# A change to a kernel

A Trainium2 kernel in raw Bass for eight cores. Each change is traced through the code before it is run; then its result is given, and at the end why.

## The kernel

This version passes the check below. Parts that the changes do not touch are left out, as marked.

~~~python
import concourse.bass as bass
from concourse import mybir
from contextlib import ExitStack
F32 = mybir.dt.float32
F16 = mybir.dt.float16
I32 = mybir.dt.int32
ALU = mybir.AluOpType
ACT = mybir.ActivationFunctionType
AX = mybir.AxisListType
CORES = 8
P = 128
E = 256
HALVES = E // P
HEADS, DH, MEM = 4, 32, 4
NB = 3
CH = 256
TPC = CH // P
LN_EPS = 1e-5
NORM_MIN = 1e-12
ROOT_E = float(E) ** 0.5
W_SCALE = 2.0 ** 9
H_SCALE = 2.0 ** 10
GATE_SCALE = W_SCALE * H_SCALE
# ... lines 24 to 26 left out
COLS_X = SEGMENTS + 2
# ... lines 28 to 32 left out
def token_phase(nc, keep, args):
    (x, txt, bases, w_spline, b_spline, w_base, b_base, w_qkv, mem_k, mem_v, w_out, b_out, g_out, g_pre,
     w_ih, w_hh, b_ih, b_hh) = args
    rows, xr_words, xr, hid, ident, ones = [keep[k] for k in ("rows", "xr_words", "xr", "hid", "ident", "ones")]
    wih, whh = keep["wih"], keep["whh"]
# ... lines 38 to 44 stand in the diff
    AHEAD = 3
    assert N * WC == T
    with ExitStack() as ctx:
        def sb(name, shape, dt=F32):
            return ctx.enter_context(nc.sbuf_tensor(name, shape, dt))
        def sem(name):
            return ctx.enter_context(nc.semaphore(name))
        wsp = sb("wsp", [P, 2, NB, HALVES, E], F16)
        wba = sb("wba", [P, HALVES, E])
        wqkv = sb("wqkv", [P, 2, HALVES, 3 * P], F16)
        wo = sb("wo", [P, E])
        hbase = sb("hbase", [P, HALVES, NB])
        gpre = sb("gpre", [P, HALVES])
        bias_rows = sb("bias_rows", [1, 2, E])
        tok_bias = sb("tok_bias", [P, E])
        bo = sb("bo", [P, E])
        go = sb("go", [P, E])
        mk = sb("mk", [P, MEM])
        mv = sb("mv", [MEM, P])
# ... lines 64 to 67 left out
        hh_bias = sb("hh_bias", [1, 8 * P])
# ... lines 69 to 72 left out
        kmx = sb("kmx", [P, C + 1])
# ... lines 74 to 80 left out
        cw = sb("cw", [P, E])
        cwg = sb("cwg", [P, E])
        xc = [sb(f"xc{i}", [P, HALVES, CH]) for i in range(2)]
        spl = sb("spl", [P, NB, HALVES, CH])
        spl_parts = [sb(f"spl_parts{i}", [P, 2, NB, HALVES, CH], F16) for i in range(2)]
        slu = [sb(f"slu{i}", [P, HALVES, CH]) for i in range(2)]
        un = [sb(f"un{i}", [P, TPC, E]) for i in range(2)]
# ... lines 88 to 100 left out
        qmax = sb("qmax", [P, TPC * HEADS])
        qsum = sb("qsum", [P, TPC * HEADS])
# ... lines 103 to 109 left out
        bank = [ctx.enter_context(nc.psum_tensor(f"bank{i}", [P, 512], F32)) for i in range(8)]
        p_tok = bank[0:2]
        p_uT, p_k, p_q, p_v, p_qT, p_c = bank[2:8]
# ... lines 113 to 116 left out
        squares = sb("squares", [P, WIDE, E])
        wun_both = sb("wun_both", [P, 2, WIDE, E])
        wun = [wun_both[:, 0], wun_both[:, 1]]
        wsp32 = wun_both[:].rearrange("p a t e -> p (a t e)")[:, 0:NB * HALVES * E]\
            .rearrange("p (j h e) -> p j h e", j=NB, h=HALVES)
        wqkv32 = squares[:].rearrange("p t e -> p (t e)")[:, 0:HALVES * 3 * P].rearrange("p (h c) -> p h c", h=HALVES)
        gate_bias = squares[0:1].rearrange("o t e -> o (t e)")
        wlast = ekT_both[:].rearrange("p a t d -> p (a t d)")
        qT_all, kT_all = hid[:, 0, :], hid[:, 1, :]
# ... lines 126 to 136 stand in the diff
        mem_trs = sem("mem_trs")
        x_in = [sem("x_in0"), sem("x_in1")]
        txt_in = sem("txt_in")
        tanh_ready = sem("tanh_ready")
# ... lines 141 to 148 stand in the diff
        h_taken = sem("h_taken")
        stat_a = sem("stat_a")
        stat_b = sem("stat_b")
        roots_in = sem("roots_in")
        roots = sem("roots")
# ... lines 154 to 197 left out
        last_out = sem("last_out")
        bias_sum = sem("bias_sum")
        bias_in = sem("bias_in")
        parts = sem("parts")
        PARTS = ((1, 0), (0, 0), (0, 1))
        SPLINES = (NB - 1, *range(NB - 1))
        POOL_NB = NB - 1
        def chunk(c, width=CH):
            return slice(c * width, (c + 1) * width)
        def tiles(c, per=TPC):
            return slice(c * per, (c + 1) * per)
        LSEG = T // SEGMENTS
        KSEG = WC // LSEG
        assert KSEG * LSEG == WC
# ... lines 212 to 214 left out
            return p_w[:].rearrange("p (k l) -> p l k", l=LSEG)
        block = ctx.enter_context(nc.Block())
        @block.sync
        def _(sp):
            def load_x(k):
# ... lines 220 to 248 stand in the diff
                        .then_inc(bias_in, 16)
        @block.gpsimd
        def _(pool):
            pool.memset(expo[:, 0, :], -0.5).then_inc(consts, 1)
            pool.memset(expo[:, 1, :], 0.5).then_inc(consts, 1)
            pool.memset(eps2[:, 0, :], LN_EPS).then_inc(consts, 1)
            pool.memset(eps2[:, 1, :], 0.0).then_inc(consts, 1)
            pool.memset(ident[:], 0.0).then_inc(consts, 1)
            pool.memset(ones[:], 1.0).then_inc(consts, 1)
            pool.memset(head_mask[:], 0.0).then_inc(consts, 1)
            pool.memset(root_expo[:], -0.5).then_inc(consts, 1)
            pool.memset(w_row[:], W_SCALE).then_inc(consts, 1)
            pool.memset(ones16[:], 1.0).then_inc(consts, 1)
            pool.wait_ge(consts, 10)
            pool.affine_select(out=ident[:], in_=ident[:], compare_op=ALU.not_equal, fill=1.0, base=0,
                               pattern=[[-1, P]], channel_multiplier=1).then_inc(consts, 1)
            for h in range(HEADS):
# ... lines 266 to 283 stand in the diff
                if step == 0:
                    ins = pool.tensor_scalar(src[:, 1::4, :], src[:, 1::4, :], 0.5, None, ALU.mult)
                elif step <= 2:
                    ins = pool.tensor_scalar(src[:, half], src[:, half], W_SCALE, None, ALU.mult)
                elif step <= 4:
                    ins = pool.tensor_copy(dst[:, 0, k, half], src[:, half])
                else:
                    ins = pool.tensor_tensor(dst[:, 1, k], src, dst[:, 0, k], ALU.subtract)
                ins.then_inc(parts, 1)
            def splines_low(k):
                reach(pool, tok_psum, k - 1)
                for n, j in enumerate(SPLINES):
                    if n > 0:
# ... lines 297 to 305 stand in the diff
                for t in range(TPC):
# ... lines 307 to 317 stand in the diff
            for i in range(2):
                pool.memset(wun[i][:, :, E - 1:E], 1.0).then_inc(pad_set, 1)
            pool.memset(xr[:, :, :, :, 0:1], 0.0).then_inc(pad_set, 1)
            for j in range(-2, N):
                if j >= 0:
# ... lines 323 to 326 left out
                    pool.tensor_tensor(wshift[j % 2][:], wminus[j % 2][:], wrstd[j % 2][:], ALU.mult).then_inc(wshift_ready, 1)
                if j + 2 < N:
                    k = j + 2
                    pool.wait_ge(sq_ready, k + 1)
                    pool.tensor_scalar(sumsq[k % 3][:], sumsq[k % 3][:], NORM_MIN * NORM_MIN, None, ALU.max)\
                        .then_inc(rn_step, 1)
                    pool.wait_ge(rn_step, k + 1)
                    reach(pool, h1_ready, k - 1)
# ... lines 335 to 342 stand in the diff
                act.activation(unT[:, 0], p_uT[:], ACT.Copy).then_inc(uhi_ready, 1)
            def splines(k, c):
                act.wait_ge(x_in[k % 2], 16 * (k // 2 + 1))
                reach(act, tok_psum, k - 1)
                reach(act, silu_ready, k)
                act.activation(slu[k % 2][:], xc[k % 2][:], ACT.Tanh, scale=0.5).then_inc(tanh_ready, 1)
                for n, j in enumerate(SPLINES):
                    reach(act, *((spl_low, k) if n == 0 else (low_pool, k * POOL_NB)))
                    for h in range(HALVES):
                        for dst in (spl[:, j, h, :], spl_parts[k % 2][:, 0, j, h, :]):
                            ins = act.activation(dst, xc[k % 2][:, h, :], ACT.Tanh, scale=hbase[:, h, j:j + 1])
# ... lines 354 to 364 stand in the diff
            def keys_exp(j):
                act.activation(kT_all[:, chunk(j, WC)], kT_all[:, chunk(j, WC)], ACT.Exp, bias=kneg[:, 0:1],
                               accum_out=zparts[:, j:j + 1]).then_inc(ek_ready, 1)
# ... lines 368 to 374 stand in the diff
                    act.activation(mem_e[:], mk[:], ACT.Exp, bias=kneg[:, 0:1], accum_out=zparts[:, N:N + 1])\
                        .then_inc(mem_exp, 1)
                    keys_exp(0)
                if i >= 3:
                    queries_kept(i - 3)
                if 0 <= i - 2 < C:
                    c = i - 2
                    if c < C - 1:
                        keys(c)
                    act.wait_ge(v_psum, c + 1)
                    act.activation(v_all[:, tiles(ORDER[c]), :].rearrange("p t d -> p (t d)"), p_v[:, 0:CH], ACT.Copy,
# ... lines 386 to 393 stand in the diff
                keys_exp(j)
            queries_kept(C - 1)
            act.wait_ge(cT_psum, 1)
            act.activation(cT[:], p_c[:, 0:P], ACT.Copy).then_inc(cT_ready, 1)
            act.wait_ge(pad_set, 3)
            for j in range(-AHEAD, N + 1):
                if 0 <= j < N:
# ... lines 401 to 403 left out
                    for t in range(WIDE):
                        ins = act.activation(wun[j % 2][:, t, 0:E - 1], rows[:, j * WIDE + t, 0:E - 1], ACT.Identity,
# ... lines 406 to 408 left out
                if k < N:
# ... lines 410 to 412 left out
                    for t in range(WIDE):
                        ins = act.activation(squares[:, t, :], p_y[t // 2][:, chunk(t % 2, E)], ACT.Square,
                                             accum_out=sumsq[k % 3][:, t:t + 1])
                    ins.then_inc(sq_ready, 1)
                if j >= 1:
                    act.wait_ge(wT_psum, j)
                    for h in range(HALVES):
                        ins = act.activation(xr_cols(0, h, j - 1), by_segment(p_wT[(j - 1) % 2][h]), ACT.Copy, scale=H_SCALE)
                    ins.then_inc(xhi_ready, 1)
        @block.tensor
        def _(pe):
            pe.wait_ge(consts, 11 + HEADS)
            def tokens(k, t):
                out, tok = p_tok[k % 2][:, chunk(t, E)], chunk(t, P)
                if t == 0:
                    pe.wait_ge(silu_ready, k + 1)
                for h in range(HALVES):
                    pe.matmul(out, slu[k % 2][:, h, tok], wba[:, h, :], start=(h == 0), stop=False)
                products = [(j, h, wp, sp) for j in SPLINES[:1] for wp, sp in PARTS for h in range(HALVES)]
# ... lines 432 to 438 stand in the diff
                        elif (wp, sp) == PARTS[2]:
                            pe.wait_ge(low_pool, k * POOL_NB + SPLINES.index(j))
                    mm = pe.matmul(out, spl_parts[k % 2][:, sp, j, h, tok], wsp[:, wp, j, h, :], start=False,
                                   stop=((j, h, wp, sp) == products[-1]))
                return mm
            def turned_queries(c):
                pe.wait_ge(qn_ready, c + 1)
                reach(pe, qT_ready, c)
                for t in range(TPC):
# ... lines 448 to 458 stand in the diff
                    for h in range(HALVES):
                        for t in range(TPC):
                            mm = pe.transpose(p_uT[:, h * CH + t * P:h * CH + (t + 1) * P],
# ... lines 462 to 467 stand in the diff
                                pe.matmul(p_c[:, 0:E], ones16[:], wsp[:, wp, j, h, :],
                                          start=(wp == 1 and j == 0 and h == 0), stop=False)
# ... lines 470 to 481 stand in the diff
                            mm = pe.matmul(p_k[:, 0:CH], wqkv[:, wp, h, P:2 * P], unT[:, up, chunk(h)],
                                           start=(h == 0 and (wp, up) == PARTS[0]), stop=(h == 1 and (wp, up) == PARTS[2]))
                    mm.then_inc(k_psum, 1)
                    for part, dst, taken, done in ((0, p_q, qs_ready, q_psum), (2, p_v, v_kept, v_psum)):
                        reach(pe, taken, i - 1)
                        for t in range(TPC):
                            for h in range(HALVES):
                                for wp, up in PARTS:
                                    mm = pe.matmul(dst[:, chunk(t, P)], unT[:, up, h * CH + t * P:h * CH + (t + 1) * P],
                                                   wqkv[:, wp, h, part * P:(part + 1) * P],
                                                   start=(h == 0 and (wp, up) == PARTS[0]),
                                                   stop=(h == 1 and (wp, up) == PARTS[2]))
# ... lines 494 to 496 left out
            pe.wait_ge(h_taken, CI)
            pe.wait_ge(uT_ready, C)
            pe.wait_ge(mem_exp, 1)
            pe.transpose(p_mem[0:MEM, 0:P], mem_e[:], ident[:]).then_inc(mem_tr, 1)
            pe.wait_ge(v_kept, C)
            for j in range(N + 1):
# ... lines 503 to 509 left out
                if j == 0:
                    pe.wait_ge(mem_trs, 1)
                    pe.matmul(p_c[:, 0:P], mem_eT[:], mv[:], start=True, stop=False)
                else:
                    pe.wait_ge(eT_ready, j)
                    for t in range(WIDE):
                        mm = pe.matmul(p_c[:, 0:P], ekT[(j - 1) % 2][:, t, :], v_all[:, (j - 1) * WIDE + t, :],
                                       start=False, stop=(j == N and t == WIDE - 1))
            mm.then_inc(c_psum, 1)
            turned_queries(C - 1)
            pe.wait_ge(cn_ready, 1)
            pe.transpose(p_c[:, 0:P], cnorm[:], ident[:]).then_inc(cT_psum, 1)
            pe.wait_ge(cT_ready, 1)
            pe.matmul(p_c[:, P:P + E], cT[:], wo[:], start=True, stop=True).then_inc(cw_psum, 1)
            pe.wait_ge(cw_ready, 1)
            pe.wait_ge(qT_ready, C)
            def out_rows(j, mat, dst, taken, done):
                reach(pe, taken, j)
                for t in range(WIDE):
                    mm = pe.matmul(dst[t // 2][:, chunk(t % 2, E)], qT_all[:, j * WC + t * P:j * WC + (t + 1) * P],
# ... lines 530 to 543 left out
                    for h in range(HALVES):
                        for t in range(WIDE):
                            mm = pe.transpose(p_wT[c % 2][h][:, chunk(t, P)], wun[c % 2][:, t, h * P:(h + 1) * P],
                                              ident[:])
                    mm.then_inc(wT_psum, 1)
# ... lines 549 to 562 stand in the diff
                dve.tensor_tensor(unT[:, 1], p_uT[:], unT[:, 0], ALU.subtract).then_inc(uT_ready, 1)
            def queries(d, q3, qt3):
                dve.wait_ge(q_psum, d + 1)
                dve.tensor_reduce(qmax[:], q3, AX.X, ALU.max).then_inc(qstep, 1)
                dve.wait_ge(qstep, 3 * d + 1)
                reach(dve, qT_psum, d - 1)
                dve.tensor_tensor(qt3, q3, qmax[:].unsqueeze(2).broadcast_to([P, G, DH]), ALU.subtract)\
                    .then_inc(qs_ready, 1)
            def keys_max(d):
                dve.wait_ge(k_kept, d + 1)
                dve.tensor_reduce(kmx[:, d:d + 1], kT_all[:, chunk(ORDER[d])], AX.X, ALU.max).then_inc(kstep, 1)
# ... lines 574 to 592 stand in the diff
                    for t in range(TPC):
                        dve.bn_aggr(mvar[:, t, :], stats[:, t, :]).then_inc(stat_b, 1)
                    dve.wait_ge(stat_b, (c + 1) * TPC)
                    dve.tensor_tensor(vroot[:], mvar[:, 0:TPC, 1].unsqueeze(1).broadcast_to([P, 2, TPC]), eps2[:],
                                      ALU.add).then_inc(roots_in, 1)
# ... lines 598 to 600 left out
                if 0 <= d < C - 1:
                    queries(d, q3, qt3)
                    keys_max(d)
                elif d == C - 1:
                    keys_max(d)
                    dve.wait_ge(kstep, C + 1)
                    dve.tensor_reduce(kmax[:], kmx[:], AX.X, ALU.max).then_inc(kstep, 1)
                    dve.wait_ge(kstep, C + 2)
                    dve.tensor_scalar(kneg[:], kmax[:], -1.0, None, ALU.mult).then_inc(kstep, 1)
                    queries(d, q3, qt3)
                if 0 <= c < C:
                    dve.wait_ge(roots, c + 1)
                    dve.tensor_tensor(nrm[:], proot[:, 0, :], proot[:, 1, :], ALU.mult).then_inc(small, 1)
                    reach(dve, s_ready, (c - 1) * TPC)
                    dve.tensor_scalar(sone[c % 2][:], proot[:, 0, :], 1.0, None, ALU.add).then_inc(small, 1)
                    dve.wait_ge(small, c * 6 + 1)
                    dve.tensor_scalar(nrm[:], nrm[:], NORM_MIN / ROOT_E, None, ALU.max).then_inc(small, 1)
                    dve.scalar_tensor_tensor(smean[c % 2][:], mvar[:, 0:TPC, 0], -1.0, proot[:, 0, :], ALU.mult,
                                             ALU.mult).then_inc(small, 1)
# ... lines 620 to 622 left out
                    dve.tensor_tensor(scl[:], rnrm[:], proot[:, 0, :], ALU.mult).then_inc(small, 1)
                    dve.wait_ge(small, c * 6 + 6)
                    reach(dve, uT_psum, c - 1)
                    for t in range(TPC):
                        ins = dve.tensor_scalar(un[c % 2][:, t, :], here[:, t, :], mvar[:, t, 0:1], scl[:, t:t + 1],
                                                ALU.subtract, ALU.mult)
                    ins.then_inc(un_ready, 1)
                if 0 <= d < C:
                    dve.wait_ge(q_exp, d + 1)
                    dve.tensor_reduce(qsum[:], qt3, AX.X, ALU.add).then_inc(qstep, 1)
                    dve.wait_ge(qstep, 3 * d + 2)
                    dve.reciprocal(qsum[:], qsum[:]).then_inc(qstep, 1)
# ... lines 635 to 665 stand in the diff
            for j in range(N):
                dve.wait_ge(e_psum, j + 1)
                dve.tensor_copy(ekT[j % 2].rearrange("p t d -> p (t d)"), p_eT[j % 2][:]).then_inc(eT_ready, 1)
            dve.tensor_reduce(zsum[:], zparts[:], AX.X, ALU.add).then_inc(zstep, 1)
            dve.wait_ge(zstep, 1)
# ... lines 671 to 673 left out
            dve.scalar_tensor_tensor(cnorm[:], p_c[:, 0:P], zinv[:, 0:1], head_mask[:], ALU.mult, ALU.mult)\
                .then_inc(cn_ready, 1)
            dve.wait_ge(cw_psum, 1)
            dve.tensor_tensor(cw[:], p_c[:, P:P + E], bo[:], ALU.add).then_inc(cw_ready, 1)
            dve.wait_ge(cw_ready, 1)
            dve.tensor_tensor(cwg[:], cw[:], go[:], ALU.mult).then_inc(cwg_ready, 1)
            def xlo(j, h):
                dve.wait_ge(xhi_ready, j + 1)
                return dve.scalar_tensor_tensor(xr_cols(1, h, j), by_segment(p_wT[j % 2][h]), H_SCALE, xr_cols(0, h, j), ALU.mult,
                                                ALU.subtract)
            for j in range(N + 3):
                if j < N:
                    dve.wait_ge(rn_ready, j + 1)
                    dve.wait_ge(yg_psum, j + 1)
                    for t in range(WIDE):
                        row = rows[:, j * WIDE + t, :]
                        ins = dve.scalar_tensor_tensor(row, p_yg[t // 2][:, chunk(t % 2, E)], rn[j % 2][:, t:t + 1], row,
                                                       ALU.mult, ALU.add)
# ... lines 692 to 694 left out
                if j < N:
                    dve.wait_ge(h1_ready, j + 1)
                    for t in range(WIDE):
                        dve.bn_stats(stats[:, t, :], rows[:, j * WIDE + t, :]).then_inc(wstat_a, 1)
                if j >= 3:
                    xlo(j - 3, 1).then_inc(xlo_ready, 1)
                if j < N:
# ... lines 702 to 706 left out
                    dve.tensor_scalar(wminus[j % 2][:], wmean[:, :, 0], -1.0, None, ALU.mult)
                    reach(dve, wrstd_ready, j)
                    dve.tensor_scalar(wvar[:], wmean[:, :, 1], LN_EPS, None, ALU.add).then_inc(wvar_ready, 1)
def scan_phase(nc, keep, w_lin, b_lin, fw, bw, T):
# ... lines 711 to 714 left out
    S, L = SEGMENTS, T // SEGMENTS
# ... lines 716 to 719 left out
    assert S * L == T and STEPS % GROUP == 0 and G2 * COLS <= 512 and L % 2 == 0
    assert WARM <= L and WARM % GROUP == 0
    with ExitStack() as ctx:
        def sb(name, shape, dt=F32):
            return ctx.enter_context(nc.sbuf_tensor(name, shape, dt))
        def sem(name):
            return ctx.enter_context(nc.semaphore(name))
# ... lines 727 to 746 left out
        def full_h(eng, h, dst, n):
            return eng.tensor_tensor(dst, fo[:, h, 1, 0:n, 1], tc[:, h, 0:n], ALU.mult)
# ... lines 749 to 775 left out
        PARTS = ((1, 0), (0, 0), (0, 1))
        HIGH, LOW = PARTS[:2], PARTS[2]
        block = ctx.enter_context(nc.Block())
        @block.gpsimd
        def _(pool):
# ... lines 781 to 783 left out
            pool.tensor_tensor(wd1[:], wlin[:, :, 1], wlin[:, :, 0], ALU.subtract).then_inc(small_ready, 1)
            pool.tensor_tensor(margin[:], blin[:, 0:1], blin[:, 1:2], ALU.subtract).then_inc(small_ready, 1)
            pool.tensor_scalar(nfw[:], fwt[:], -1.0, None, ALU.mult).then_inc(small_ready, 1)
            pool.tensor_tensor(fmb[:], fwt[:], bwt[:], ALU.subtract).then_inc(small_ready, 1)
            pool.wait_ge(small_ready, 4)
            pool.tensor_copy(wdiff[:], wd1[:].unsqueeze(2).broadcast_to([P, HALVES, P])).then_inc(small_ready, 1)
# ... lines 790 to 796 left out
        def _(sp):
            for dst, src in ((wlin, w_lin), (blin, b_lin.broadcast_to([P, 2])), (fwt, fw), (bwt, bw)):
                sp.dma_start(dst[:], src).then_inc(small_in, 16)
        @block.scalar
        def _(act):
# ... lines 802 to 834 left out
        def _(pe):
            BLOCKS = [(half, pair, g) for half in range(HALVES) for pair in range(2) for g in range(G2)]
            def x_block(grp, half, pair, g):
# ... lines 838 to 840 left out
                for kc in range(HALVES):
                    for wp, xp in PARTS:
                        mm = pe.matmul(out, wih[:, wp, kc, m, :],
                                       xr[:, xp, kc, l0:l0 + GROUP, k0:k0 + S],
                                       start=(g == 0 and kc == 0 and (wp, xp) == PARTS[0]), stop=False,
# ... lines 846 to 858 left out
            for t in range(1, STEPS):
# ... lines 860 to 881 left out
                for part in PARTS:
# ... lines 883 to 885 left out
                for part in PARTS:
                    mm(part, 0, 1, 3)
                for part in PARTS:
# ... lines 889 to 895 left out
            with pe.If(pe.value_load(broken[0:1, 0:1], min_val=0, max_val=1) > 0):
                with pe.Fori(0, S) as seg, pe.Fori(0, L // 2) as i:
                    for par in range(2):
                        at = pe.snap(i * (2 * COLS_X) + seg + (par * COLS_X + 1))
                        pe.wait_ge(solo_h, 2 * HALVES)
                        pe.sem_inc(solo_h, -2 * HALVES)
                        for half, pair, g in BLOCKS:
                            m = half * 4 + pair * 2 + g
                            out = gates(0, half, pair)[:, g, 0, 0:1]
                            for kc in range(HALVES):
                                for wp, xp in PARTS:
                                    pe.matmul(out, wih[:, wp, kc, m, :], xr_flat[:, xp, kc, bass.ds(at, 1)],
                                              start=(g == 0 and kc == 0 and (wp, xp) == PARTS[0]), stop=False,
                                              skip_group_check=True)
                                    last = pe.matmul(out, whh[:, wp, kc, m, :], hop[:, par, xp, kc, 0:1],
# ... lines 911 to 913 left out
        def _(dve):
            dve.wait_ge(zeroed, 3)
            def i_times_g(h, par, n):
                return dve.scalar_tensor_tensor(cpair[:, h, par, 2:2 * n + 2:2], gi[:, h, 1, 0:n], 1.0,
                                                gi[:, h, 0, 0:n], ALU.add, ALU.mult)
            def new_c(h, par, n):
                return dve.tensor_tensor_scan(cpair[:, h, 1 - par, 0:2 * n],
                                              fo[:, h, 0, 0:n, :].rearrange("p k two -> p (k two)"),
                                              cpair[:, h, par, 1:2 * n + 1], 0.0, ALU.mult, ALU.add)
            def high_h(h, new, n):
                return dve.scalar_tensor_tensor(hop[:, new, 0, h, 0:n], fo[:, h, 1, 0:n, 1], H_SCALE, tc[:, h, 0:n],
                                                ALU.mult, ALU.mult)
            def low_h(h, new, src, n):
                return dve.scalar_tensor_tensor(hop[:, new, 1, h, 0:n], src, H_SCALE, hop[:, new, 0, h, 0:n],
                                                ALU.mult, ALU.subtract)
# ... lines 929 to 946 left out
            for h in range(HALVES):
# ... lines 948 to 950 left out
                ins_h = dve.tensor_tensor(joint[:, 0, h, :], warm_h[:, h, 1:S], hid_at(h, STEPS - 1)[:, 0:S - 1],
                                          ALU.subtract)
                ins_h.then_inc(joint_step, 1)
                dve.tensor_tensor(joint[:, 1, h, :], warm_c[:, h, 1:S],
                                  cpair[:, h, STEPS % 2, 1:2 * S - 2:2], ALU.subtract).then_inc(joint_step, 1)
            flat = "p a h k -> p (a h k)"
            dve.wait_ge(joint_step, 4)
            dve.tensor_scalar(below[:].rearrange(flat), joint[:].rearrange(flat), JOINT_TOL, None, ALU.is_le)\
                .then_inc(warm_kept, 1)
            dve.wait_ge(warm_kept, HALVES + 1)
            dve.scalar_tensor_tensor(joint[:].rearrange(flat), joint[:].rearrange(flat), -JOINT_TOL,
                                     below[:].rearrange(flat), ALU.is_ge, ALU.mult).then_inc(warm_kept, 1)
            dve.wait_ge(warm_kept, HALVES + 2)
            dve.tensor_reduce(holds[:], joint[:].rearrange(flat), AX.X, ALU.min).then_inc(joint_step, 1)
# ... lines 965 to 967 left out
            with dve.If(dve.value_load(broken[0:1, 0:1], min_val=0, max_val=1) > 0):
                dve.memset(cpair[:], 0.0).then_inc(solo_h, HALVES)
                dve.memset(hop[:], 0.0).then_inc(solo_h, HALVES)
                with dve.Fori(0, T // 2) as i:
                    for par in range(2):
                        at = dve.snap(i * 2 + par)
# ... lines 974 to 983 left out
                        for h in range(HALVES):
                            high_h(h, 1 - par, 1).then_inc(solo_h, 1)
                            full_h(dve, h, hid[:, h, bass.ds(at, 1)], 1).then_inc(solo_h32, 1)
                        dve.wait_ge(solo_h32, HALVES)
                        dve.sem_inc(solo_h32, -HALVES)
                        for h in range(HALVES):
                            low_h(h, 1 - par, hid[:, h, bass.ds(at, 1)], 1).then_inc(solo_h, 1)
def output_phase(nc, keep, out, T):
    rows, hid, ident, ones = keep["rows"], keep["hid"], keep["ident"], keep["ones"]
# ... lines 993 to 996 left out
    with ExitStack() as ctx:
        def sb(name, shape, dt=F32):
            return ctx.enter_context(nc.sbuf_tensor(name, shape, dt))
        def sem(name):
            return ctx.enter_context(nc.semaphore(name))
# ... lines 1002 to 1025 left out
        def _(sp):
            for n in range(N):
                sp.wait_ge(rows_ready, n + 1)
                sp.dma_start(out[cols(n), :].rearrange("(t p) d -> p t d", p=P), done_rows[n][:])\
                    .then_inc(stored, 16)
            sp.wait_ge(stored, 16 * N)
        @block.tensor
        def _(pe):
# ... lines 1034 to 1047 left out
        def _(pool):
            for n in range(N):
                pool.wait_ge(share_ready, n + 1)
                pool.wait_ge(twice_ready, n + 1)
                pool.tensor_tensor(part[:, cols(n)], part[:, cols(n)], share[n % 2][:], ALU.add).then_inc(weighted, 1)
        @block.scalar
        def _(act):
            for n in range(N):
                act.activation(part[:, cols(n)], hid[:, 0, cols(n)], ACT.Copy, scale=2.0).then_inc(twice_ready, 1)
                act.wait_ge(w_ready, n + 1)
                reach(act, weighted, n - 1)
                act.activation(share[n % 2][:], w[n % 2][:], ACT.Copy, scale=nfw[:, 0:1]).then_inc(share_ready, 1)
# ... lines 1060 to 1064 left out
        def _(dve):
            def scan(n):
# ... lines 1067 to 1069 left out
                dve.tensor_tensor_scan(inc[:, cols(n)], ones[:, 0:1].broadcast_to([P, COLS]), w[n % 2][:], start,
                                       ALU.mult, ALU.add).then_inc(inc_ready, 1)
            def gather(n):
                dve.wait_ge(weighted, n + 1)
                dve.wait_ge(inc_ready, n + 1)
                dve.scalar_tensor_tensor(part[:, cols(n)], inc[:, cols(n)], fmb[:, 0:1], part[:, cols(n)], ALU.mult,
                                         ALU.add).then_inc(part_sum, 1)
            for n in range(N + 1):
                if n < N:
# ... lines 1079 to 1081 left out
                    dve.scalar_tensor_tensor(w[n % 2][:], p_logit[n % 4][:], margin[:, 0:1], hid[:, 0, cols(n)],
                                             ALU.is_gt, ALU.mult).then_inc(w_ready, 1)
# ... lines 1084 to 1088 left out
            dve.tensor_scalar(totb[:], inc[:, T - 1:T], bwt[:, 0:1], None, ALU.mult).then_inc(tot_ready, 1)
            gather(N - 1)
            for n in range(N):
                dve.wait_ge(part_psum, n + 1)
                dve.tensor_tensor(done_rows[n][:], p_part[n % 4][:].rearrange("p (t d) -> p t d", d=P),
                                  rows[:, n * TILES:(n + 1) * TILES, 0:P], ALU.add).then_inc(rows_ready, 1)
def build(nc, x, txt, bases, w_spline, b_spline, w_base, b_base, w_qkv, mem_k, mem_v, w_out, b_out, g_out, g_pre,
          w_ih, w_hh, b_ih, b_hh, w_lin, b_lin, fw, bw, out):
    T = x.shape[1] + txt.shape[0]
    L = T // SEGMENTS
    with ExitStack() as ctx:
# ... lines 1100 to 1102 left out
        keep = {
            "rows": sb("rows", [P, T // P, E]),
# ... lines 1105 to 1117 left out
        token_phase(nc, keep, (x, txt, bases, w_spline, b_spline, w_base, b_base, w_qkv, mem_k, mem_v, w_out, b_out,
                               g_out, g_pre, w_ih, w_hh, b_ih, b_hh))
        scan_phase(nc, keep, w_lin, b_lin, fw, bw, T)
        output_phase(nc, keep, out, T)
def layout(inputs):
    import numpy as np
    a = {k: np.asarray(v) for k, v in inputs.items()}
    B, C = a["x"].shape[0], a["x"].shape[1]
    def rows(w):
        return np.ascontiguousarray(w.reshape(HALVES, P, -1).transpose(1, 0, 2))
    def weights(order):
        def features(w, axis):
            halves = np.split(w, HALVES, axis=axis)
            return np.concatenate([halves[h] for h in order], axis=axis)
        def gate_tiles(w):
            v = w.reshape(4, HALVES, P, HALVES, P)[list(GATES)][:, order][:, :, :, order]
            return np.ascontiguousarray(v.transpose(4, 3, 1, 0, 2).reshape(P, HALVES, 8, P))
        def gate_row(b):
            return np.ascontiguousarray(b.reshape(4, HALVES, P)[list(GATES)][:, order].transpose(1, 0, 2)
                                        .reshape(1, 8 * P))
        def row(v):
            return np.ascontiguousarray(features(v.reshape(1, E), 1))
        def column(v):
            return np.ascontiguousarray(features(v.reshape(E), 0).reshape(HALVES, P).T)
        return {
            "bases": rows(a["L0_tok_bases"]),
            "w_spline": np.ascontiguousarray(features(a["L0_tok_W_spline"], 0).T.reshape(HALVES, P, NB, E)
                                             .transpose(1, 2, 0, 3)),
            "b_spline": row(a["L0_tok_b_spline"]),
            "w_base": rows(features(a["L0_tok_W_base"], 0).T),
            "b_base": row(a["L0_tok_b_base"]),
            "w_qkv": rows(features(a["L0_attn_w_qkv"], 0)),
            "mem_k": np.ascontiguousarray(a["L0_attn_mem_kv"][0].reshape(P, MEM)),
            "mem_v": np.ascontiguousarray(a["L0_attn_mem_kv"][1].reshape(P, MEM).T),
# ... lines 1152 to 1156 left out
            "w_hh": gate_tiles(a["L0_ffn_W_hh"]),
# ... lines 1158 to 1167 left out
    for core in range(CORES):
# ... lines 1169 to 1188 left out
~~~

## The check

Each version is built for the chip and then run in the instruction-level simulator with its race detector on. The run must end, and the outputs must be finite and agree with the reference within bounds. A version can fail by a data race, a semaphore race, a deadlock, NaN or inf, wrong values, a read of memory that it has not written, or a refusal by the build. The simulator fills memory that was never written with NaN and refuses most reads of bytes that still belong to an earlier tile.

## Change 1, to the kernel above

~~~diff
--- before.py
+++ after.py
@@ -38,7 +38,11 @@
     T = x.shape[1] + txt.shape[0]
     CI, CT = x.shape[1] // CH, txt.shape[0] // CH
     C = CI + CT
-    ORDER = [*range(CI, C), *range(CI)]
+    ORDER = list(range(CI))
+    for n, at in enumerate((3, 8)):
+        ORDER.insert(at, CI + n)
+    IMAGE = [c if c < CI else None for c in ORDER] + [None, None]
+    assert sorted(ORDER) == list(range(C)) and IMAGE[:2] == [0, 1]
     WIDE = 4
     WC = WIDE * P
     N = T // WC
@@ -126,11 +130,21 @@
         v_all = xr_words[:, 0:T].rearrange("p (t d) -> p t d", d=P)
         staged = xr_words[:, T:T + 2 * HALVES * 8 * P].rearrange("p (w k m c) -> p w k m c", w=2, k=HALVES, m=8)
         hbase_in = sem("hbase_in")
-        wsp_in = sem("wsp_in")
+        hbase_ready = sem("hbase_ready")
+        wsp_in = [sem(f"wsp_in{j}") for j in range(NB)]
+        wba_in = sem("wba_in")
+        wba_ready = sem("wba_ready")
+        wqkv_in = sem("wqkv_in")
+        wqkv_step = sem("wqkv_step")
+        wqkv_ready = sem("wqkv_ready")
+        bias_rows_in = sem("bias_rows_in")
+        wsp_step = sem("wsp_step")
+        wsp_ready = sem("wsp_ready")
+        whh_in = sem("whh_in")
         weights_in = sem("weights_in")
         lstm_in = sem("lstm_in")
         consts = sem("consts")
-        prep = sem("prep")
+        tok_bias_ready = sem("tok_bias_ready")
         bias_psum = sem("bias_psum")
         mem_exp = sem("mem_exp")
         mem_tr = sem("mem_tr")
@@ -141,8 +155,6 @@
         spline_ready = sem("spline_ready")
         spl_low = sem("spl_low")
         low_pool = sem("low_pool")
-        w_scaled = sem("w_scaled")
-        w_high = sem("w_high")
         uhi_ready = sem("uhi_ready")
         silu_ready = sem("silu_ready")
         tok_psum = sem("tok_psum")
@@ -220,29 +232,34 @@
                 reach(sp, silu_ready, k - 1)
                 reach(sp, spline_ready, (k - 1) * NB)
                 sp.dma_start(xc[k % 2][:], x[:, chunk(k)].rearrange("(h p) n -> p h n", p=P)).then_inc(x_in[k % 2], 16)
+            sp.dma_start(hbase[:], bases).then_inc(hbase_in, 16)
+            load_x(0)
+            for j in SPLINES:
+                sp.dma_start(wsp32[:, j], w_spline[:, j]).then_inc(wsp_in[j], 16)
+            sp.dma_start(wba[:], w_base).then_inc(wba_in, 16)
+            load_x(1)
+            for dst, src in ((gpre[:], g_pre), (wqkv32, w_qkv)):
+                sp.dma_start(dst, src).then_inc(wqkv_in, 16)
+            for dst, src in ((bias_rows[0:1, 0, :], b_spline), (bias_rows[0:1, 1, :], b_base)):
+                sp.dma_start(dst, src).then_inc(bias_rows_in, 16)
+            load_x(2)
             for c in range(CI, C):
                 sp.dma_start(rows[:, tiles(c), :], txt[chunk(c - CI), :].rearrange("(t p) d -> p t d", p=P))\
                     .then_inc(txt_in, 16)
-            for dst, src in ((hbase[:], bases), (gpre[:], g_pre), (wqkv32, w_qkv)):
-                sp.dma_start(dst, src).then_inc(hbase_in, 16)
-            load_x(0)
-            for dst, src in ((wsp32, w_spline), (wba[:], w_base), (bias_rows[0:1, 0, :], b_spline),
-                             (bias_rows[0:1, 1, :], b_base)):
-                sp.dma_start(dst, src).then_inc(wsp_in, 16)
-            load_x(1)
-            for dst, src in ((wo, w_out), (mk, mem_k), (mv, mem_v), (bo, b_out.broadcast_to([P, E])),
-                             (go, g_out.broadcast_to([P, E]))):
-                sp.dma_start(dst[:], src).then_inc(weights_in, 16)
-            sp.dma_start(staged[:, 0], w_hh).then_inc(lstm_in, 16)
             sp.dma_start(staged[:, 1], w_ih).then_inc(lstm_in, 16)
             sp.dma_start(wlast, w_ih[P - 1:P, HALVES - 1].rearrange("o m c -> o (m c)").broadcast_to([P, 8 * P]))\
                 .then_inc(lstm_in, 16)
             sp.dma_start(hh_bias[:], b_hh).then_inc(lstm_in, 16)
-            sp.wait_ge(prep, 2)
+            sp.wait_ge(wqkv_ready, 1)
             sp.dma_start(gate_bias, b_ih).then_inc(lstm_in, 16)
-            for k in range(2, CI):
+            load_x(3)
+            sp.dma_start(staged[:, 0], w_hh).then_inc(whh_in, 16)
+            for dst, src in ((wo, w_out), (mk, mem_k), (mv, mem_v), (bo, b_out.broadcast_to([P, E])),
+                             (go, g_out.broadcast_to([P, E]))):
+                sp.dma_start(dst[:], src).then_inc(weights_in, 16)
+            for k in range(4, CI):
                 load_x(k)
-                if k == 4:
+                if k == 7:
                     sp.wait_ge(bias_sum, 1)
                     sp.wait_ge(last_out, HALVES)
                     sp.dma_start(staged[P - 1:P, 1, HALVES - 1].rearrange("o m c -> o (m c)"), gate_bias)\
@@ -266,18 +283,20 @@
                 pool.wait_ge(consts, 11 + h)
                 pool.memset(head_mask[h * DH:(h + 1) * DH, h * DH:(h + 1) * DH], float(DH) ** -0.5)\
                     .then_inc(consts, 1)
-            def last_feature_out():
-                pool.wait_ge(lstm_in, 5 * 16)
-                for k in range(HALVES):
-                    w = staged[:, 1, k].rearrange("p m c -> p (m c)")
-                    pool.tensor_tensor(w, w, wlast, ALU.subtract).then_inc(last_out, 1)
-                pool.tensor_tensor(gate_bias, gate_bias, hh_bias[:], ALU.add).then_inc(bias_sum, 1)
+            def last_feature_out(k):
+                pool.wait_ge(lstm_in, 4 * 16)
+                w = staged[:, 1, k].rearrange("p m c -> p (m c)")
+                pool.tensor_tensor(w, w, wlast, ALU.subtract).then_inc(last_out, 1)
+                if k == 0:
+                    pool.tensor_tensor(gate_bias, gate_bias, hh_bias[:], ALU.add).then_inc(bias_sum, 1)
             STEPS = 6
             SPLIT = 2 * HALVES * STEPS
             def split_step(n):
                 w, k, step = n // (HALVES * STEPS), n // STEPS % HALVES, n % STEPS
                 dst, src = (whh, wih)[w], staged[:, w, k]
                 half = slice(4 * (1 - step % 2), 4 * (2 - step % 2))
+                if n == 0:
+                    pool.wait_ge(whh_in, 16)
                 if n == HALVES * STEPS:
                     pool.wait_ge(bias_in, 16)
                 reach(pool, parts, n)
@@ -297,9 +316,12 @@
                         pool.wait_ge(spline_ready, k * NB + n + 1)
                         pool.tensor_tensor(spl_parts[k % 2][:, 1, j], spl[:, j], spl_parts[k % 2][:, 0, j], ALU.subtract)\
                             .then_inc(low_pool, 1)
+            pool.wait_ge(consts, 11 + HEADS)
+            splines_low(0)
+            split = 0
             for i in range(C):
-                if CT <= i + 1 < C:
-                    splines_low(i + 1 - CT)
+                if IMAGE[i + 1] is not None:
+                    splines_low(IMAGE[i + 1])
                 pool.wait_ge(roots_in, i + 1)
                 pool.tensor_tensor(proot[:], vroot[:], expo[:], ALU.pow).then_inc(roots, 1)
                 pool.wait_ge(un_ready, i + 1)
@@ -307,11 +329,13 @@
                     row = rows[:, ORDER[i] * TPC + t, :]
                     pool.tensor_scalar(row, row, sone[i % 2][:, t:t + 1], smean[i % 2][:, t:t + 1], ALU.mult, ALU.add)\
                         .then_inc(s_ready, 1)
-                if i == CT:
-                    last_feature_out()
-                if CT + 2 <= i < CT + 2 + SPLIT:
-                    split_step(i - CT - 2)
-            for n in range(C - CT - 2, SPLIT):
+                if 2 <= i < 2 + HALVES:
+                    last_feature_out(i - 2)
+                elif i >= 2 + HALVES:
+                    for _ in range(1 if IMAGE[i + 1] is not None else 2):
+                        split_step(split)
+                        split += 1
+            for n in range(split, SPLIT):
                 split_step(n)
             pool.wait_ge(c_psum, 1)
             pool.wait_ge(parts, SPLIT)
@@ -335,8 +359,6 @@
                     pool.tensor_tensor(rn[k % 2][:], sumsq[k % 3][:], root_expo[:], ALU.pow).then_inc(rn_ready, 1)
         @block.scalar
         def _(act):
-            act.wait_ge(w_scaled, HALVES)
-            act.activation(wqkv[:, 0], wqkv32, ACT.Copy).then_inc(w_high, 1)
             def rows_high(c):
                 act.wait_ge(uT_psum, c + 1)
                 reach(act, v_psum, c)
@@ -354,11 +376,9 @@
                     ins.then_inc(spline_ready, 1)
                     if n == 0 and c >= 0:
                         rows_high(c)
-            act.wait_ge(prep, 1)
+            act.wait_ge(hbase_ready, 1)
             splines(0, -1)
-            rows_high(0)
-            act.wait_ge(w_scaled, HALVES + 1)
-            act.activation(wsp[:, 0], wsp32, ACT.Copy).then_inc(w_high, 1)
+            splines(1, -1)
             def keys(c):
                 act.wait_ge(k_psum, c + 1)
                 act.activation(kT_all[:, chunk(ORDER[c])], p_k[:, 0:CH], ACT.Copy, scale=1.0 / W_SCALE).then_inc(k_kept, 1)
@@ -368,7 +388,7 @@
             def queries_kept(c):
                 act.wait_ge(qT_psum, c + 1)
                 act.activation(qT_all[:, chunk(ORDER[c])], p_qT[:, 0:CH], ACT.Copy).then_inc(qT_ready, 1)
-            for i in range(2, C + 2):
+            for i in range(1, C + 2):
                 if i - 2 == C - 1:
                     keys(C - 1)
                     act.wait_ge(kstep, C + 3)
@@ -386,8 +406,8 @@
                                    scale=1.0 / W_SCALE).then_inc(v_kept, 1)
                     act.wait_ge(qs_ready, c + 1)
                     act.activation(qt[c % 2][:], qt[c % 2][:], ACT.Exp, scale=1.0 / W_SCALE).then_inc(q_exp, 1)
-                if 1 <= i + 1 - CT < CI:
-                    splines(i + 1 - CT, i - 1)
+                if i + 1 < C and IMAGE[i + 1] is not None:
+                    splines(IMAGE[i + 1], i - 1)
                 elif i - 1 < C:
                     rows_high(i - 1)
             for j in range(1, N):
@@ -432,7 +452,11 @@
                 products += [(j, h, wp, sp) for wp, sp in PARTS for j in SPLINES[1:] for h in range(HALVES)]
                 for j, h, wp, sp in products:
                     if t == 0 and (j, h, wp, sp) == (SPLINES[0], 0, *PARTS[0]):
+                        if k == 0:
+                            pe.wait_ge(wsp_ready, 1)
                         pe.wait_ge(spl_low, k + 1)
+                    if t == 0 and k == 0 and (j, h, wp, sp) == (SPLINES[1], 0, *PARTS[0]):
+                        pe.wait_ge(wsp_ready, NB)
                     if t == 0 and h == 0 and j != SPLINES[0]:
                         if (wp, sp) == PARTS[0]:
                             pe.wait_ge(spline_ready, k * NB + SPLINES.index(j) + 1)
@@ -448,11 +472,11 @@
                     mm = pe.transpose(p_qT[:, chunk(t, P)], qt[c % 2][:, t, :], ident[:])
                 mm.then_inc(qT_psum, 1)
             for i in range(C + 1):
-                k = i - CT
-                if 0 <= k < CI:
+                k = IMAGE[i]
+                if k is not None:
                     reach(pe, h_taken, k - 1)
                     if k == 0:
-                        pe.wait_ge(prep, 3)
+                        pe.wait_ge(wba_ready, 1)
                     tokens(k, 0)
                 if 0 <= i - 1 < C:
                     pe.wait_ge(un_ready, i)
@@ -462,6 +486,7 @@
                                               un[(i - 1) % 2][:, t, h * P:(h + 1) * P], ident[:])
                     mm.then_inc(uT_psum, 1)
                 if k == 0:
+                    pe.wait_ge(bias_rows_in, 2 * 16)
                     for wp in (1, 0):
                         for j in range(NB):
                             for h in range(HALVES):
@@ -470,12 +495,12 @@
                     for r in range(2):
                         mm = pe.matmul(p_c[:, 0:E], w_row[:], bias_rows[0:1, r, :], start=False, stop=(r == 1))
                     mm.then_inc(bias_psum, 1)
-                if 0 <= k < CI:
+                if k is not None:
                     tokens(k, 1).then_inc(tok_psum, 1)
                 if 0 <= i - 1 < C:
                     pe.wait_ge(uT_ready, i)
                     if i == 1:
-                        pe.wait_ge(prep, 2)
+                        pe.wait_ge(wqkv_ready, 1)
                     reach(pe, k_kept, i - 1)
                     for h in range(HALVES):
                         for wp, up in PARTS:
@@ -549,14 +574,41 @@
         @block.vector
         def _(dve):
             G = TPC * HEADS
-            dve.wait_ge(hbase_in, 3 * 16)
-            dve.tensor_scalar(hbase[:], hbase[:], 0.5, None, ALU.mult).then_inc(prep, 1)
+            dve.wait_ge(hbase_in, 16)
+            dve.tensor_scalar(hbase[:], hbase[:], 0.5, None, ALU.mult).then_inc(hbase_ready, 1)
+            def spline_weights(n):
+                j = SPLINES[n]
+                flat = "p h e -> p (h e)"
+                dve.wait_ge(wsp_in[j], 16)
+                dve.tensor_scalar(wsp32[:, j].rearrange(flat), wsp32[:, j].rearrange(flat), 0.5 * W_SCALE, None, ALU.mult)\
+                    .then_inc(wsp_step, 1)
+                dve.wait_ge(wsp_step, 2 * n + 1)
+                dve.tensor_copy(wsp[:, 0, j], wsp32[:, j]).then_inc(wsp_step, 1)
+                dve.wait_ge(wsp_step, 2 * n + 2)
+                dve.tensor_tensor(wsp[:, 1, j], wsp32[:, j], wsp[:, 0, j], ALU.subtract).then_inc(wsp_ready, 1)
+            def image_parts(k):
+                dve.wait_ge(tanh_ready, k + 1)
+                dve.scalar_tensor_tensor(slu[k % 2][:], slu[k % 2][:], 1.0, xc[k % 2][:], ALU.add, ALU.mult)\
+                    .then_inc(silu_ready, 1)
+                j = SPLINES[0]
+                dve.wait_ge(spline_ready, k * NB + 1)
+                dve.tensor_tensor(spl_parts[k % 2][:, 1, j], spl[:, j], spl_parts[k % 2][:, 0, j], ALU.subtract)\
+                    .then_inc(spl_low, 1)
+            spline_weights(0)
+            image_parts(0)
+            spline_weights(1)
+            dve.wait_ge(wba_in, 16)
+            dve.tensor_scalar(wba[:], wba[:], 0.5 * W_SCALE, None, ALU.mult).then_inc(wba_ready, 1)
+            spline_weights(2)
+            image_parts(1)
+            dve.wait_ge(wqkv_in, 2 * 16)
             for h in range(HALVES):
                 dve.tensor_scalar(wqkv32[:, h, :], wqkv32[:, h, :], gpre[:, h:h + 1], W_SCALE, ALU.mult, ALU.mult)\
-                    .then_inc(w_scaled, 1)
-            dve.wait_ge(w_scaled, HALVES)
-            dve.wait_ge(w_high, 1)
-            dve.tensor_tensor(wqkv[:, 1], wqkv32, wqkv[:, 0], ALU.subtract).then_inc(prep, 1)
+                    .then_inc(wqkv_step, 1)
+            dve.wait_ge(wqkv_step, HALVES)
+            dve.tensor_copy(wqkv[:, 0], wqkv32).then_inc(wqkv_step, 1)
+            dve.wait_ge(wqkv_step, HALVES + 1)
+            dve.tensor_tensor(wqkv[:, 1], wqkv32, wqkv[:, 0], ALU.subtract).then_inc(wqkv_ready, 1)
             dve.wait_ge(consts, 11 + HEADS)
             def rows_low(c):
                 dve.wait_ge(uhi_ready, c + 1)
@@ -574,19 +626,20 @@
             for i in range(1, C + 2):
                 c = i - 1
                 if 0 <= c < C:
-                    here = rows[:, tiles(ORDER[c]), :]
-                    if c < CT:
+                    here, k = rows[:, tiles(ORDER[c]), :], IMAGE[c]
+                    if k is None:
                         dve.wait_ge(txt_in, 16 * CT)
                     else:
-                        if c == CT:
+                        if k == 0:
                             dve.wait_ge(bias_psum, 1)
-                            dve.tensor_scalar(tok_bias[:], p_c[:, 0:E], 1.0 / W_SCALE, None, ALU.mult).then_inc(prep, 1)
-                            dve.wait_ge(prep, 4)
-                        dve.wait_ge(tok_psum, c - CT + 1)
-                        dve.scalar_tensor_tensor(here, p_tok[c % 2][:].rearrange("p (t e) -> p t e", e=E), 1.0 / W_SCALE,
+                            dve.tensor_scalar(tok_bias[:], p_c[:, 0:E], 1.0 / W_SCALE, None, ALU.mult)\
+                                .then_inc(tok_bias_ready, 1)
+                            dve.wait_ge(tok_bias_ready, 1)
+                        dve.wait_ge(tok_psum, k + 1)
+                        dve.scalar_tensor_tensor(here, p_tok[k % 2][:].rearrange("p (t e) -> p t e", e=E), 1.0 / W_SCALE,
                                                  tok_bias[:].unsqueeze(1).broadcast_to([P, TPC, E]), ALU.mult, ALU.add)\
                             .then_inc(h_taken, 1)
-                        dve.wait_ge(h_taken, c - CT + 1)
+                        dve.wait_ge(h_taken, k + 1)
                     for t in range(TPC):
                         dve.bn_stats(stats[:, t, :], here[:, t, :]).then_inc(stat_a, 1)
                     dve.wait_ge(stat_a, (c + 1) * TPC)
@@ -635,31 +688,14 @@
                     dve.wait_ge(qstep, 3 * d + 3)
                     dve.tensor_tensor(qt3, qt3, qsum[:].unsqueeze(2).broadcast_to([P, G, DH]), ALU.mult)\
                         .then_inc(qn_ready, 1)
-                k = i + 1 - CT
-                if k == 0:
-                    dve.wait_ge(wsp_in, 4 * 16)
-                    flat = "p j h e -> p (j h e)"
-                    dve.tensor_scalar(wsp32.rearrange(flat), wsp32.rearrange(flat), 0.5 * W_SCALE, None, ALU.mult)\
-                        .then_inc(w_scaled, 1)
-                    dve.tensor_scalar(wba[:], wba[:], 0.5 * W_SCALE, None, ALU.mult)
-                    rows_low(c)
-                    dve.wait_ge(w_scaled, HALVES + 1)
-                    dve.wait_ge(w_high, 2)
-                    dve.tensor_tensor(wsp[:, 1], wsp32, wsp[:, 0], ALU.subtract).then_inc(prep, 1)
-                if 0 <= k < CI:
-                    dve.wait_ge(tanh_ready, k + 1)
-                    dve.scalar_tensor_tensor(slu[k % 2][:], slu[k % 2][:], 1.0, xc[k % 2][:], ALU.add, ALU.mult)\
-                        .then_inc(silu_ready, 1)
-                    j = SPLINES[0]
-                    dve.wait_ge(spline_ready, k * NB + 1)
-                    dve.tensor_tensor(spl_parts[k % 2][:, 1, j], spl[:, j], spl_parts[k % 2][:, 0, j], ALU.subtract)\
-                        .then_inc(spl_low, 1)
-                if k == 0:
+                if i + 1 < C and IMAGE[i + 1] is not None:
+                    image_parts(IMAGE[i + 1])
+                if i == 4:
                     dve.wait_ge(weights_in, 16 * 5)
                     dve.tensor_reduce(kmx[:, C:C + 1], mk[:], AX.X, ALU.max).then_inc(kstep, 1)
                     dve.tensor_scalar(go[:], go[:], ROOT_E, None, ALU.mult)
                     dve.tensor_scalar(bo[:], bo[:], 1.0 / HEADS, None, ALU.mult)
-                elif 0 <= c < C:
+                if 0 <= c < C:
                     rows_low(c)
             dve.wait_ge(mem_tr, 1)
             dve.tensor_copy(mem_eT[:], p_mem[0:MEM, 0:P]).then_inc(mem_trs, 1)
~~~

### Trace

1. Hunks in diff order.
 - ORDER mixes text chunks in at positions 3 and 8; new IMAGE list.
 - Semaphores: prep, w_scaled and w_high go; hbase_ready, wsp_in[3], wba_*, wqkv_*, bias_rows_in, wsp_step, wsp_ready, whh_in and tok_bias_ready come.
 - SP: loads reordered, lstm_in now 4 DMAs, bias_in store at k == 7.
 - Pool: splines_low(0) before the loop, last_feature_out(k) per half, split steps spread by IMAGE.
 - ACT: weight high halves removed, splines(1,-1) added, loop from i=1.
 - PE: waits on wba_ready, wsp_ready, bias_rows_in, wqkv_ready; k from IMAGE.
 - DVE: spline_weights, image_parts, wqkv split, p_tok[k % 2], memory weights at i == 4.

2. Indices. `assert sorted(ORDER) == list(range(C))` forces CT=2. The input shapes are not printed; CI=8 serves as the worked case. ORDER=[0,1,2,8,3,4,5,6,9,7], IMAGE=[0,1,2,None,3,4,5,6,None,7,None,None]. PE reads up to IMAGE[C], Pool up to IMAGE[C], and ACT and DVE guard with `i + 1 < C`. All are inside C+2 entries. Each image k appears once, ascending, so counters by k stay monotone.

3. Weights for the splines. `sp.dma_start(wsp32[:, j], w_spline[:, j]).then_inc(wsp_in[j], 16)`: one semaphore per DMA, waited at its full 16. layout gives w_spline as P, NB, HALVES, E, so the shapes match. DVE scales (wsp_step 2n+1), waits, copies to fp16 (2n+2), waits, subtracts (wsp_ready). For n=0 the waits are 1 and 2, for n=2 they are 5 and 6. The Trainium skill's VectorE page says a same-engine read after write needs a semaphore; each has one. The operands are in SBUF, fp32 in and fp16 out, legal on VectorE.

4. Does PE read wsp before it is ready? The first group of products uses only SPLINES[0]=2, after `pe.wait_ge(wsp_ready, 1)`. The second begins with (SPLINES[1], 0, 1, 0), exactly the test before `pe.wait_ge(wsp_ready, NB)`. The bias matmuls over all j come after tokens(0,0), and bias_rows is covered by 2*16. slu and wba follow silu_ready and wba_ready. Closed.

5. wqkv. gpre and wqkv32 raise wqkv_in to 32, waited in full. Two scalings make wqkv_step 2, the copy makes it 3, and both are waited. wqkv_ready follows the last read of wqkv32. gate_bias lies in the same squares bytes; SP issues its DMA after `sp.wait_ge(wqkv_ready, 1)`, so the overwrite is ordered. ACT no longer reads wqkv32.

6. Start-up, tested for a cycle. ACT splines(0) needs hbase_ready and x_in[0]=16. DVE spline_weights(0) needs only a DMA; image_parts(0) then gives silu_ready 1 and spl_low 1. Pool splines_low(0) gives low_pool 2. ACT splines(1) needs silu_ready 1, spl_low 1, low_pool 2: available. SP load_x(2) needs silu_ready 1 and spline_ready 3, and everything those need was issued before it. DVE image_parts(1) needs tanh_ready 2 and spline_ready 4, neither behind PE. PE i=0 then yields bias_psum and tok_psum 1.

7. Trip i=1. ACT splines(2,0) needs tok_psum 1, silu_ready 2, spl_low 2; after n=0 it runs rows_high(0), which needs uT_psum 1. PE i=1 reaches that after tokens(1,0) and un_ready 1. DVE c=0 needs tok_psum 1 and roots 1. Pool i=0 gives roots after splines_low(1), needing spline_ready 6, which splines(1) supplied. DVE image_parts(2) needs spline_ready 7, posted before rows_high(0). Then rows_low(0) needs uhi_ready 1. Pool i=1 splines_low(2) needs spline_ready 9, after rows_high(0). No cycle.

8. Middle trips with a gap. At i=2 IMAGE[3] is None: ACT does rows_high(1) alone and DVE only rows_low(1). At i=3 splines(3,2) needs tok_psum 2, silu_ready 3, low_pool 6, all earlier. PE i=4, k=3 waits h_taken 2. At i=8 splines(7,7) needs tok_psum 6, silu_ready 7, low_pool 14; Pool i=7 has already supplied roots 8, which DVE needs for c=7. PE i=9 runs tokens(7). The last image chunk is c=9, and its h_taken makes CI=8 as PE waits later.

9. PSUM banks. PE writes p_tok[k % 2], and DVE reads `p_tok[k % 2]` after tok_psum k+1. The next writer of that bank, k+2, waits h_taken k+1. If DVE had kept c % 2, c=4 with k=3 would take the wrong bank; it uses k. The bias in p_c is read at c=0 after bias_psum, and the later p_c writes follow through un_ready and mem_exp. p_uT is rewritten only after uT_ready of the previous trip, which PE has waited. Closed.

10. xc, spl and slu reuse. load_x(k) waits silu_ready k-1 and spline_ready (k-1)*NB, covering readers of k-2. spl at k=1 is overwritten after spl_low 1 (j=2) and low_pool 2 (the other two). spl_parts[0] and slu[0] at k=2 wait tok_psum 1.

11. LSTM weights. lstm_in has four DMAs and the wait is 4*16. Pool i=2 and i=3 do the halves, giving last_out 2 and bias_sum 1. SP at k=7 waits both, then stores row P-1. Split steps: i=4..9 run 1,1,1,2,1,2 = 8, and the tail runs 8..23, so SPLIT=24 in order with `reach(pool, parts, n)`. Step 0 waits whh_in; step 12 waits bias_in, in the tail. SP gets to whh after load_x(3), which needs silu_ready 2 and spline_ready 6. wlast (in ekT) is last read at Pool i=3, ordered before DVE's ekT writes by later roots.

12. Memory weights. DVE at i=4 waits weights_in 80, issued before load_x(4), so SP is not waiting on DVE there. kstep gets C+1 increments before the C+1 wait: C from keys_max and one here. mk, mv and wo reach ACT and PE through kstep and mem_exp. Text rows are read at c=3 and c=8 after txt_in 32.

13. Removed rows_low in the k == 0 branch: the tail is now `if 0 <= c < C: rows_low(c)`, once per c. ACT's rows_high also runs once per c, from i=1. The consts are waited by Pool before its loop (11+HEADS) and by DVE before its own. Semaphores grow by ten; the total is in lines left out, against 256 on the core. SBUF does not grow.

14. Values: the fp16 high parts are rounded by DVE instead of ACT, but the low part subtracts the stored high part, so the sum holds. Chunk order changes only where ORDER maps writes; attention keys are exponentiated after kstep C+3.

15. No fault remains. The riskiest new access is PE's early use of wsp in tokens(0,0), closed by `pe.wait_ge(wsp_ready, NB)`; next is the gate_bias DMA, closed by wqkv_ready. The remaining doubt is in the lines left out. The forecast is a pass.

Verdict before the run: it passes the check (chance of passing: 86 in 100).

### Result

The version passed the check. It also gave the right result on a Trainium2 chip.

## Why change 1 passed

A near version failed with a data race:

~~~text
RaceCondition: Serialization hazard (Pool instruction with Q7 core 0 writing SBUF partitions 96-111 then Pool instruction with Q7 core 6 writing SBUF partitions 96-111): the earlier instruction is Pool instruction #20 and engine Pool is only synchronized with Pool instructions through #19 when the current instruction issues; two Q7 cores both reading, or both writing, the same 16 SBUF partitions at the same time can corrupt data and hang the Pool engine (seen on trn2 hardware). Make the Pool engine wait for the earlier instruction's completion before it issues the current one.
Earlier instruction:
[cut]
~~~

From that version to this one:

~~~diff
--- before.py
+++ after.py
@@ -317,4 +317,5 @@
                         pool.tensor_tensor(spl_parts[k % 2][:, 1, j], spl[:, j], spl_parts[k % 2][:, 0, j], ALU.subtract)\
                             .then_inc(low_pool, 1)
+            pool.wait_ge(consts, 11 + HEADS)
             splines_low(0)
             split = 0
~~~

The tightest spot is the start of the Pool queue. The constants end with `pool.memset(head_mask[h * DH:(h + 1) * DH, h * DH:(h + 1) * DH], ...)`. At h = 3 this starts at partition 96, so Q7 core 0 writes 96-111. In the near version `splines_low(0)` follows directly with a `tensor_tensor` over all 128 partitions, in which core 6 writes 96-111. That operation's `spline_ready` wait is met by ACT, whose start needs only `hbase_ready` and `x_in`, and `reach(pool, tok_psum, k - 1)` with k = 0 asks for a count of -1, which holds nothing back. Neither carries the memset's completion.

`pool.wait_ge(consts, 11 + HEADS)` does: 10 memsets, one `affine_select` and 4 mask memsets make 15. The near version lacks only this line. Its message names core 0 then core 6 on 96-111 and Pool instruction #20. The last mask memset is very likely the earlier instruction, with `splines_low(0)` likely the later.

Before the change, Pool's first work behind the mask memsets came after `roots_in`, which DVE raises only after `dve.wait_ge(consts, 11 + HEADS)`. The rule is in the message, and the Trainium skill's GPSIMD page agrees that consecutive Pool instructions are no barrier between Q7 cores.

The trace in hindsight. The forecast was right, but the closest risk was barely treated. Step 13 says "The consts are waited by Pool before its loop (11+HEADS)", which is the deciding line, without asking what it orders. Steps 1 and 6 omit it from the Pool start.

Step 15 is false in "The riskiest new access is PE's early use of wsp": the near run puts the riskiest spot at Pool's first `splines_low(0)` behind the mask memset, closed by the wait for 15.

Recounted and holding: ORDER and IMAGE for CI = 8, the 8 split steps in the loop with 16 in the tail, ten more semaphores, and `wsp_step` waits 5 and 6 for n = 2. The CI value and the semaphore total rested on lines not printed. The pass settles the semaphore total.

To carry over. When Pool work is moved ahead of a wait that used to precede it, compare the start partition of the preceding Pool instruction with that of the new one, and check that Pool waits on the earlier one's completion if different Q7 cores then touch the same 16 partitions.
